# A change to a kernel

A Trainium2 kernel in raw Bass. Each change is traced through the code before it is run; then its result is given, and at the end why.

## The inputs

From the reference program:

~~~python
kernel_name = 'mk_conv_attn_hybrid_d2_conv_nchw1024_r4_29b6e8'
~~~

The reference program's inputs, by name, type and shape:

~~~text
x: float32 [16, 256, 14, 14]
L0_conv_w1: float32 [64, 256, 1, 1]
L0_conv_b1: float32 [64]
L0_conv_g1: float32 [64]
L0_conv_be1: float32 [64]
L0_conv_w2: float32 [64, 64, 3, 3]
L0_conv_b2: float32 [64]
L0_conv_g2: float32 [64]
L0_conv_be2: float32 [64]
L0_conv_w3: float32 [256, 64, 1, 1]
L0_conv_b3: float32 [256]
L0_conv_g3: float32 [256]
L0_conv_be3: float32 [256]
L0_conv_residual_scale: float32 [1]
L1_attn_w_qkv: float32 [256, 768]
L1_attn_w_out: float32 [256, 256]
L1_attn_b_out: float32 [256]
L1_ffn_gate_w: float32 [256, 8]
L1_ffn_gate_b: float32 [8]
L1_ffn_w1: float32 [8, 256, 1024]
L1_ffn_b1: float32 [8, 1024]
L1_ffn_w2: float32 [8, 1024, 256]
L1_ffn_b2: float32 [8, 256]
~~~

## The kernel

This version passes the check below. Parts that the changes do not touch are left out, as marked.

~~~python
from contextlib import ExitStack
import concourse.bass as bass
from concourse import mybir
F32 = mybir.dt.float32
I32 = mybir.dt.int32
FR = mybir.dt.float32r
U32 = mybir.dt.uint32
ALU = mybir.AluOpType
ACT = mybir.ActivationFunctionType
X = mybir.AxisListType.X
B, C, HW, SIDE = 16, 256, 196, 14
TOKENS = B * HW
MID = 64
HALF = HW // 2
TILES = B * 2
CHUNKS = 8
CW = 2 * HW
HEADS, DH = 16, 16
E, FF = 8, 1024
BN_EPS = LN_EPS = 1e-5
COLS = -(-TOKENS // 128)
NONE = E * COLS
ROW = C + E
SLOTS = (2 * TOKENS - E) // 128 + E
W1HI, W1LO, W2HI, W2LO = 0, 2 * FF, 4 * FF, 6 * FF
WSET = 8 * FF
BSET = FF + C
UNITS = 2 * E
UW = 2 * FF
EARLY = 4
LAG = {"in": 0, "norm": 1, "qkv": 2, "soft": 3, "ctx": 4, "out": 5, "norm2": 6}
STEPS = {
# ... lines 33 to 47 left out
ROUTE_LAG = 8
SLOTS_A = B + 9
HOT_LAG = 11
POOL_HALVES = 14
RING = 6
def after(stage, engine, name, i):
    steps = STEPS[stage][engine]
    return i * len(steps) + steps.index(name) + 1
def moe_block(nc, x, w1t, w2t, w3t, norms, res_scale, wqkv, wout, bout, gate_w, gate_b, ew1, ew2, eb, out):
    split_w = nc.dram_tensor("split_weights", [E, 128, 2, 2 * UW], F32, kind="Internal").ap()
    norm_rows = nc.dram_tensor("normalised_rows", [TOKENS + 128, ROW], F32, kind="Internal").ap()
    ctx = ExitStack()
    with ctx:
        def sb(name, shape, dt=F32):
            return ctx.enter_context(nc.sbuf_tensor(name, shape, dt))
        def sem(name):
            return ctx.enter_context(nc.semaphore(name))
# ... lines 65 to 122 left out
        meta = sb("meta", [128, 2])
        raw = [wset[:, a * 3 * UW:a * 3 * UW + UW].bitcast(F32) for a in range(2)]
        part_hi = [wset[:, a * 3 * UW + UW:a * 3 * UW + 2 * UW] for a in range(2)]
        part_lo = [wset[:, a * 3 * UW + 2 * UW:(a + 1) * 3 * UW] for a in range(2)]
        with ExitStack() as scope:
            def mem(name, shape, dt=F32):
                return scope.enter_context(nc.sbuf_tensor(name, shape, dt))
            pad = mem("pad", [128, B * 256], FR)
            mid2 = mem("mid2", [128, TOKENS], FR)
            relu = mem("relu", [128, 2, CW])
            w1s = mem("w1s", [128, 2, 128])
            w2s = mem("w2s", [128, 9, MID])
            w2h = mem("w2h", [128, 9, 2, MID], FR)
            w2l = mem("w2l", [128, 9, 2, MID], FR)
            w3s = mem("w3s", [128, C])
            w3h = mem("w3h", [128, C], FR)
            w3l = mem("w3l", [128, C], FR)
            padrow = scope.enter_context(nc.sbuf_tensor("padrow", [128, ROW], F32))
        with ExitStack() as scope:
            def mem(name, shape):
                return scope.enter_context(nc.sbuf_tensor(name, shape, F32))
            rows = mem("rows", [HALF, RING, 2, ROW])
            tc = mem("tc", [128, 2, 2, HW])
            xh = mem("xh", [HALF, 2, 2, C])
            qe = mem("qe", [HALF, 2, 2 * C])
            qn = mem("qn", [HALF, 2, 2 * C])
            ek = mem("ek", [128, 2, 2, HW])
            vT = mem("vT", [128, 3, 2, HW])
            ekt = mem("ekt", [HALF, 2, 2, C])
            cT = mem("cT", [128, 2, 2, 128])
            pr = mem("pr", [128, 2, 2, C])
            xT2 = mem("xT2", [128, 2, 2, HW])
        xrTh = sb("xrTh", [128, 2, C], FR)
        xrTl = sb("xrTl", [128, 2, C], FR)
        hb = sb("hb", [128, 2, FF])
        hTh = sb("hTh", [128, 2, FF], FR)
        hTl = sb("hTl", [128, 2, FF], FR)
        table_pad = sb("table_pad", [128, NONE + 1])
        yb = sb("yb", [128, 2, C])
        ys = sb("ys", [128, 2, C])
        ps = ctx.enter_context(nc.psum_tensor("ps", [128, 8, 512], F32))
        psT, psX, psQ, psK, psV = (ps[:, n, :] for n in range(5))
        psE, psC, psL = ps[:, 5, :], ps[:, 6, :], ps[:, 7, :]
        s_x = [sem(f"x_loaded{q}") for q in range(4)]
        s_w1 = sem("conv1_weights_loaded")
        s_wc = sem("conv_weights_loaded")
        s_wa = sem("attention_weights_loaded")
        s_const = sem("constants_built")
        s_conv = sem("conv_products")
        s_cst = sem("conv_stats")
        s_fin = sem("conv_coefficients")
        s_ca = sem("conv_applied")
        s_wh = sem("conv_weights_leading")
        s_wl = sem("conv_weights_rest")
        s_ph = sem("conv_input_leading")
        s_pl = sem("conv_input_rest")
        s_pp = sem("conv_input_rest_by_pool")
        s_sp = sem("softplus_steps")
        S = {st: {en: sem(f"{st}_steps_of_{en}") for en in STEPS[st]} for st in STEPS}
        s_rows = [sem(f"normalised_rows_written{a}") for a in range(RING // 2)]
        s_hrow = sem("one_hot_rows")
        s_hcol = sem("one_hot_columns")
        s_tmm = sem("table_products")
        s_tadd = sem("table_added")
        s_ids = sem("row_numbers_picked")
        s_kept = sem("row_numbers_kept")
        s_res = sem("residual_written")
        s_padw = sem("padding_written")
        s_cntp = sem("counts_summed")
        s_tab = sem("table_steps")
        s_raw = [sem(f"matrix_loaded{a}") for a in range(2)]
        s_hi = sem("leading_part_made")
        s_lo = sem("rest_made")
        s_split = [sem(f"matrix_split{a}") for a in range(2)]
        s_w = sem("expert_weights_loaded")
        s_xr = [sem(f"rows_loaded{p}") for p in range(2)]
        s_ws = sem("weight_picked")
        s_meta = sem("row_ends_kept")
        s_eT = sem("rows_turned")
        s_xhi = sem("turned_rows_leading")
        s_xlo = sem("turned_rows_rest")
        s_h = sem("hidden_products")
        s_hb = sem("hidden_biased")
        s_ge = sem("hidden_activated")
        s_hT = sem("hidden_turned")
        s_hhi = sem("turned_hidden_leading")
        s_hlo = sem("turned_hidden_rest")
        s_yp = sem("expert_products")
        s_y1 = sem("expert_biased")
        s_y = sem("expert_rows_ready")
        s_add = sem("rows_added")
        s_go = sem("adding_may_start")
        ps_chunk = lambda c, n=128: ps[0:n, c, 0:CW]
        block = ctx.enter_context(nc.Block())
        def wait_for(eng, stage, engine, name, i):
            if i >= 0:
                eng.wait_ge(S[stage][engine], after(stage, engine, name, i))
        def hot_rows(eng, q, between=None):
            g, k = q // 2, q % 2
            wait_for(eng, "route", "vec", "places", g)
            if q:
                eng.wait_ge(s_tmm, q)
            for t in range(4):
                eng.tensor_scalar(hot_row[:, t, :], iotf[0:HALF, 0:128], place[:, g % 2, 1, k, t:t + 1], None,
                                  ALU.is_equal).then_inc(s_hrow, 1)
                if between:
                    between()
        def hot_cols(eng, q, between=None):
            g, k = q // 2, q % 2
            wait_for(eng, "route", "vec", "places", g)
            if q:
                eng.wait_ge(s_tmm, q)
            for t in range(4):
                eng.tensor_scalar(hot_col[:, t, :], iotf[0:HALF, :], place[:, g % 2, 0, k, t:t + 1],
                                  tokid[:, 4 * g + t:4 * g + t + 1], ALU.is_equal, ALU.mult).then_inc(s_hcol, 1)
                if between:
                    between()
        @block.sync
        def _(sp):
            for q in range(4):
                for k in range(2):
                    sp.dma_start(img[:, 4 * q:4 * q + 4, k * HW:(k + 1) * HW],
                                 x[4 * q:4 * q + 4, k * 128:(k + 1) * 128, :].rearrange("b p n -> p b n")
                                 ).then_inc(s_x[q], 16)
                if q == 0:
                    for m in range(2):
                        sp.dma_start(w1s[:, :, m * MID:(m + 1) * MID],
                                     w1t.rearrange("(k p) m -> p k m", p=128)).then_inc(s_w1, 16)
            sp.dma_start(vecs[:, :, :, :], norms).then_inc(s_wc, 16)
            for h in range(2):
                part = slice(h * MID, (h + 1) * MID)
                sp.dma_start(w2s[part, :, :], w2t.rearrange("y x i o -> i (y x) o")).then_inc(s_wc, 16)
                sp.dma_start(w3s[part, :], w3t).then_inc(s_wc, 16)
            sp.dma_start(rs[:, 0:1], res_scale.rearrange("(a b) -> a b", a=1).to_broadcast([128, 1])).then_inc(s_wc, 16)
            def load_matrix(u):
                if u >= 2:
                    sp.wait_ge(s_lo, u - 1)
                src = ew1[u // 2] if u % 2 == 0 else ew2[u // 2]
                sp.dma_start(raw[u % 2].rearrange("p (k f) -> p k f", k=2 if u % 2 == 0 else 8),
                             src.rearrange("(k p) f -> p k f", p=128)).then_inc(s_raw[u % 2], 16)
            def store_parts(u):
                sp.wait_ge(s_hi, u + 1)
                sp.wait_ge(s_lo, u + 1)
                sp.dma_start(split_w[u // 2, :, u % 2, :],
                             wset[:, (u % 2) * 3 * UW + UW:(u % 2 + 1) * 3 * UW].bitcast(F32)).then_inc(s_split[u % 2], 16)
            load_matrix(0)
            load_matrix(1)
            sp.dma_start(wq[:, :, :], wqkv.rearrange("(k p) n -> p k n", p=128)).then_inc(s_wa, 16)
            sp.dma_start(wo[:, :, :], wout.rearrange("(k p) n -> p k n", p=128)).then_inc(s_wa, 16)
            sp.dma_start(gw[:, :, :], gate_w.rearrange("(k p) n -> p k n", p=128)).then_inc(s_wa, 16)
            for j in range(2):
                sp.dma_start(bo2[:, j, :], bout.rearrange("(a n) -> a n", a=1).to_broadcast([HALF, C])).then_inc(s_wa, 16)
            for j in range(4):
                sp.dma_start(gb[:, j, :], gate_b.rearrange("(a n) -> a n", a=1).to_broadcast([HALF, E])).then_inc(s_wa, 16)
            def load_part(e, n):
                p, w = e % 2, WSET // WPARTS
                if n or e:
                    sp.wait_ge(s_w, LOAD_E * e + 16 * n)
                if n < WPARTS:
                    sp.dma_start(wset[:, p * WSET + n * w:p * WSET + (n + 1) * w].bitcast(F32),
                                 split_w[e].rearrange("p m n -> p (m n)")[:, n * w:(n + 1) * w]).then_inc(s_w, 16)
                else:
                    sp.dma_start(bset[:, p * BSET:(p + 1) * BSET],
                                 eb[e:e + 1, :].to_broadcast([128, BSET])).then_inc(s_w, 16)
            def load_expert(e):
                for n in range(WPARTS + 1):
                    load_part(e, n)
            sp.wait_ge(s_const, NCONST)
            sp.dma_start(norm_rows[TOKENS:TOKENS + 128, :], padrow[:, :]).then_inc(s_padw, 16)
            sp.dma_start(out[TOKENS:TOKENS + 128, :], padrow[:, 0:C]).then_inc(s_padw, 16)
            def split_step(u):
                store_parts(u)
                if u + 2 < UNITS:
                    load_matrix(u + 2)
            for u in range(EARLY):
                split_step(u)
            for n in range(SLOTS_A):
                if n + EARLY < UNITS:
                    split_step(n + EARLY)
                i = n - LAG["out"]
                if 0 <= i < B:
                    wait_for(sp, "out", "vec", "add", i)
                    sp.dma_start(out[i * HW:(i + 1) * HW, :].rearrange("(j p) d -> p j d", p=HALF),
                                 img[0:HALF, i, 0:2 * C].rearrange("p (j d) -> p j d", j=2)).then_inc(s_res, 16)
                if n > ROUTE_LAG and n % 2:
                    g = (n - ROUTE_LAG) // 2
                    wait_for(sp, "route", "vec", "scale", g)
                    wait_for(sp, "norm2", "act", "norm1", 2 * g + 1)
                    at = (2 * g) % RING
                    sp.dma_start(norm_rows[2 * g * HW:(2 * g + 2) * HW, :].rearrange("(j p) d -> p j d", p=HALF),
                                 rows[:, at:at + 2, :, :].rearrange("p i j d -> p (i j) d")
                                 ).then_inc(s_rows[g % (RING // 2)], 16)
                if n == UNITS - EARLY:
                    for a in range(2):
                        sp.wait_ge(s_split[a], 16 * UNITS // 2)
                if UNITS - EARLY <= n <= UNITS - EARLY + WPARTS:
                    load_part(0, n - UNITS + EARLY)
            load_expert(1)
            sp.wait_ge(s_tab, TAB_STEPS)
            ends = [sp.value_load(last_tile[0:1, e - 2:e - 1], min_val=1, max_val=SLOTS) for e in range(2, E)]
            for e in range(2, E):
                sp.wait_ge(s_y1, ends[e - 2])
                load_expert(e)
        @block.gpsimd
        def _(pool):
            count = [0]
            def built(ins):
                ins.then_inc(s_const, 1)
                count[0] += 1
                pool.wait_ge(s_const, count[0])
# ... lines 333 to 336 left out
            built(pool.memset(lt[:, :, :], 1.0))
            built(pool.iota(tokid_i[:, :], pattern=[[HALF, TILES]], base=1, channel_multiplier=1))
            built(pool.iota(iot, pattern=[[1, NONE]], base=0, channel_multiplier=0))
            built(pool.affine_select(out=ident[:, :], in_=ident[:, :], compare_op=ALU.not_equal, fill=1.0,
                                     base=0, pattern=[[-1, 128]], channel_multiplier=1))
            built(pool.affine_select(out=upper[:, :], in_=upper[:, :], compare_op=ALU.is_gt, fill=0.0,
                                     base=0, pattern=[[1, HALF]], channel_multiplier=-1))
            hv = heads[:, :].rearrange("p (h d) -> p h d", d=DH)
            built(pool.affine_select(out=hv, in_=hv, compare_op=ALU.is_ge, fill=0.0,
                                     base=0, pattern=[[-DH, 8], [0, DH]], channel_multiplier=1))
            built(pool.affine_select(out=hv, in_=hv, compare_op=ALU.is_ge, fill=0.0,
                                     base=DH - 1, pattern=[[DH, 8], [0, DH]], channel_multiplier=-1))
            built(pool.affine_select(out=lt[:, :, :], in_=lt[:, :, :], compare_op=ALU.is_ge, fill=0.0,
                                     base=0, pattern=[[1, E], [-1, E]], channel_multiplier=0))
            built(pool.iota(cnti[:, :], pattern=[[0, E]], base=TOKENS + 1, channel_multiplier=1))
            built(pool.tensor_copy(spare[:, :], cnti[:, 0:1]))
            built(pool.tensor_copy(tokid[:, :], tokid_i[:, :]))
            built(pool.tensor_copy(iotf[:, :], iot))
            built(pool.memset(table[:, :], 0.0))
            for j in range(4):
                built(pool.tensor_copy(expert_id[:, j, :], iot[0:HALF, 0:E]))
            for j in range(4):
                built(pool.tensor_scalar(expert_row[:, j, :], expert_id[:, j, :], float(128 * COLS), None, ALU.mult))
            assert count[0] == NCONST
            def split_rest(u):
                a = u % 2
                pool.wait_ge(s_hi, u + 1)
                pool.tensor_tensor(part_lo[a], raw[a], part_hi[a].bitcast(F32), ALU.subtract).then_inc(s_lo, 1)
            pool.wait_ge(s_wh, 2)
            pool.tensor_tensor(w2l[:, :, :, :], w2s[:, :, :].unsqueeze(2).to_broadcast([128, 9, 2, MID]),
                               w2h[:, :, :, :].bitcast(F32), ALU.subtract).then_inc(s_wl, 1)
            pool.tensor_tensor(w3l[:, :], w3s[:, :], w3h[:, :].bitcast(F32), ALU.subtract).then_inc(s_wl, 1)
            for u in range(2):
                split_rest(u)
            pool.wait_ge(s_lo, 2)
            for c in range(1, CHUNKS, 2):
                pool.wait_ge(s_ph, CHUNKS + c + 1)
                pool.wait_ge(s_ca, CHUNKS + c + 1)
                at = mid2[MID:128, c * CW:(c + 1) * CW]
                pool.tensor_tensor(at, relu[MID:128, c % 2, :], at.bitcast(F32), ALU.subtract).then_inc(s_pp, 1)
            pool.wait_ge(s_pp, CHUNKS // 2)
            for u in range(2, EARLY):
                split_rest(u)
            def norm_bias(i):
                wait_for(pool, "norm", "act", "norm1", i)
                t = img[0:HALF, i, 0:2 * C]
                pool.tensor_tensor(t, t, bo2[:, :, :].rearrange("p j d -> p (j d)"), ALU.add).then_inc(S["norm"]["pool"], 1)
            def soft_q(i):
                p = i % 2
                wait_for(pool, "soft", "vec", "qrec", i)
                wait_for(pool, "ctx", "pe", "ctx", i - 2)
                pool.tensor_tensor(qn[:, p, :].rearrange("p (g d) -> p g d", d=DH),
                                   qe[:, p, :].rearrange("p (g d) -> p g d", d=DH),
                                   qr[:, p, 2, :].unsqueeze(2).to_broadcast([HALF, 2 * HEADS, DH]),
                                   ALU.mult).then_inc(S["soft"]["pool"], 1)
            pool.wait_ge(s_wa, 9 * 16)
            for n in range(SLOTS_A):
                if 0 <= n - HOT_LAG < POOL_HALVES:
                    hot_cols(pool, n - HOT_LAG)
                if 0 <= n - LAG["norm"] < B:
                    norm_bias(n - LAG["norm"])
                if 0 <= n - LAG["soft"] < B:
                    soft_q(n - LAG["soft"])
                if n + EARLY < UNITS:
                    split_rest(n + EARLY)
            pool.wait_ge(s_res, 16 * B)
            for a in range(RING // 2):
                pool.wait_ge(s_rows[a], 16 * len(range(a, B // 2, RING // 2)))
            pool.wait_ge(s_padw, 32)
            def gather(i, r):
                pool.wait_ge(s_ids, i + 1)
                if not isinstance(i, int) or i >= 2:
                    pool.wait_ge(s_meta, i - 1)
                    pool.wait_ge(s_eT, i - 1)
                    pool.sem_inc(s_go, 1)
                pool.indirect_dma_start(xr[:, r % 2, :], None, norm_rows,
                                        bass.IndirectOffsetOnAxis(ids[:, r % 4, :], 0)).then_inc(s_xr[r % 2], 16)
            def add_rows(i, r):
                pool.wait_ge(s_y, i + 1)
                pool.wait_ge(s_kept, i + 1)
                if not isinstance(i, int) or i >= 1:
                    pool.wait_ge(s_add, i * 16)
                pool.sem_inc(s_go, 1)
                pool.indirect_dma_start(out, bass.IndirectOffsetOnAxis(ids_add[:, r % 2, :], 0), ys[:, r % 2, :], None,
                                        compute_op=ALU.add).then_inc(s_add, 16)
            def pool_slot(m, r):
                if not isinstance(m, int) or m + 1 < SLOTS:
                    gather(m + 1, r + 1)
                if not isinstance(m, int) or 0 <= m - 2 < SLOTS:
                    add_rows(m - 2, r + 2)
            gather(0, 0)
            for m in range(4):
                pool_slot(m, m)
            with pool.Fori(0, SLOTS // 8 - 1) as g:
                for r in range(8):
                    pool_slot(8 * g + 4 + r, r)
            for m in range(SLOTS - 4, SLOTS + 2):
                pool_slot(m, m % 4)
            pool.wait_ge(s_add, 16 * SLOTS)
        @block.scalar
        def _(act):
            def split_leading(u):
                a = u % 2
                act.wait_ge(s_raw[a], 16 * (u // 2 + 1))
                if u >= 2:
                    act.wait_ge(s_split[a], 16 * (u // 2))
                act.copy(part_hi[a], raw[a]).then_inc(s_hi, 1)
            act.wait_ge(s_wc, 16 * NCW)
            act.copy(w2h[:, :, :, :], w2s[:, :, :].unsqueeze(2).to_broadcast([128, 9, 2, MID])).then_inc(s_wh, 1)
            act.copy(w3h[:, :], w3s[:, :]).then_inc(s_wh, 1)
            for u in range(2):
                split_leading(u)
            def apply(layer, c):
                if layer == 0 and c >= 2:
                    act.wait_ge(s_pl, c - 1)
                elif layer == 1 and c < 2:
                    act.wait_ge(s_pl, CHUNKS - 1 + c)
                elif layer == 1 and c % 2:
                    act.wait_ge(s_pp, c // 2)
                elif layer == 1:
                    act.wait_ge(s_pl, CHUNKS + c // 2)
                act.activation(relu[:, c % 2, :], ps_chunk(c), ACT.Relu, bias=coef[:, layer, 1, 0:1],
                               scale=coef[:, layer, 0, 0:1]).then_inc(s_ca, 1)
            act.wait_ge(s_fin, 1)
            for c in range(CHUNKS):
                apply(0, c)
            act.wait_ge(s_sp, 1)
            act.activation(rs[:, 2:3], rs[:, 1:2], ACT.Exp, scale=-1.0).then_inc(s_sp, 1)
# ... lines 465 to 476 left out
            def in_relu(i):
                p = i % 2
                for k in range(2):
                    wait_for(act, "in", "vec", f"mix{k}", i)
                    act.activation(tc[:, p, k, :], tc[:, p, k, :], ACT.Relu,
                                   bias=coef[:, 2, 1, k:k + 1]).then_inc(S["in"]["act"], 1)
            def in_keep(i):
                wait_for(act, "in", "pe", "turn", i)
                act.copy(img[0:HALF, i, 0:2 * C], psT[0:HALF, :]).then_inc(S["in"]["act"], 1)
            def normalise(stage, which, i, n, out):
                act.wait_ge(S["root"]["vec"], n * len(STEPS["root"]["vec"]))
                for j in range(2):
                    act.activation(out[j], img[0:HALF, i, j * C:(j + 1) * C], ACT.Identity,
                                   scale=sm[:, n % 2, 1, which, j:j + 1],
                                   bias=sm[:, n % 2, 3, which, j:j + 1]).then_inc(S[stage]["act"], 1)
            def norm_norm(i, n):
                wait_for(act, "norm", "pe", "xT", i - 2)
                normalise("norm", 0, i, n, [xh[:, i % 2, j, :] for j in range(2)])
            def norm2_norm(i, n):
                if i >= RING:
                    g = (i - RING) // 2
                    act.wait_ge(s_rows[g % (RING // 2)], 16 * (g // (RING // 2) + 1))
                normalise("norm2", 1, i, n, [rows[:, i % RING, j, 0:C] for j in range(2)])
            def norm_xT(i):
                wait_for(act, "norm", "pe", "xT", i)
                wait_for(act, "qkv", "pe", "k", i - 2)
                act.copy(xT[:, i % 2, :, :].rearrange("p k n -> p (k n)"), psX[:, 0:CW]).then_inc(S["norm"]["act"], 1)
            def soft_v(i):
                wait_for(act, "qkv", "pe", "v", i)
                wait_for(act, "out", "pe", "out", i - 3)
                act.copy(vT[:, i % 3, :, :].rearrange("p k n -> p (k n)"), psV[:, 0:CW]).then_inc(S["soft"]["act"], 1)
# ... lines 508 to 516 left out
            def soft_kT(i):
                p = i % 2
                wait_for(act, "soft", "pe", "kT", i)
                wait_for(act, "ctx", "pe", "ctx", i - 2)
                act.copy(ekt[:, p, :, :].rearrange("p j d -> p (j d)"), psE[0:HALF, :]).then_inc(S["soft"]["act"], 1)
            def ctx_proj(i):
                wait_for(act, "ctx", "pe", "proj", i)
                wait_for(act, "out", "pe", "out", i - 2)
                act.copy(pr[:, i % 2, :, :].rearrange("p k d -> p (k d)"), psE[:, :]).then_inc(S["ctx"]["act"], 1)
            def norm2_xT(i):
                wait_for(act, "norm2", "pe", "xT", i)
                wait_for(act, "norm2", "pe", "logits", i - 2)
                act.copy(xT2[:, i % 2, :, :].rearrange("p k n -> p (k n)"), psL[:, 0:CW]).then_inc(S["norm2"]["act"], 1)
            def route_exp(g):
                wait_for(act, "route", "vec", "sub", g)
                act.activation(rt[:, 0], rt[:, 0], ACT.Exp).then_inc(S["route"]["act"], 1)
            for n in range(SLOTS_A):
# ... lines 534 to 538 left out
                if n >= ROUTE_LAG and n % 2 == 0 and (n - ROUTE_LAG) // 2 < B // 2:
                    route_exp((n - ROUTE_LAG) // 2)
                if n + EARLY < UNITS:
                    split_leading(n + EARLY)
                for stage, do in (("norm", norm_xT), ("norm2", norm2_xT)):
                    if 0 <= n - LAG[stage] < B:
# ... lines 545 to 547 left out
            def pick_ids(i, r):
                column = act.value_load(tbi[0:1, 1, bass.ds(i, 1)], min_val=0, max_val=NONE)
                act.copy(ids[:, r % 4, :], table_ids[:, bass.ds(column, 1)]).then_inc(s_ids, 1)
            def keep_ids(i, r):
                act.wait_ge(s_ids, i + 1)
                if not isinstance(i, int) or i >= 2:
                    act.wait_ge(s_add, 16 * i - 16)
                act.copy(ids_add[:, r % 2, :], ids[:, r % 4, :]).then_inc(s_kept, 1)
            def turned(i, p):
                act.wait_ge(s_eT, i + 1)
                act.copy(xrTh[:, p, :], ps[:, 0, 0:C]).then_inc(s_xhi, 1)
            def gelu(i, p):
                for h in range(2):
                    act.wait_ge(s_hb, 2 * i + h + 1)
                    act.activation(hb[:, p, h * 512:(h + 1) * 512], hb[:, p, h * 512:(h + 1) * 512],
                                   ACT.Gelu).then_inc(s_ge, 1)
            def turned_hidden(i, p):
                for h in range(2):
                    act.wait_ge(s_hT, 2 * i + h + 1)
                    act.copy(hTh[:, p, h * 512:(h + 1) * 512], ps[:, 3 + h, :]).then_inc(s_hhi, 1)
# ... lines 568 to 591 left out
        def _(pe):
# ... lines 593 to 611 left out
            for c in range(CHUNKS):
                for h in range(2):
                    n = 2 * c + h
                    pe.wait_ge(s_ca, CHUNKS + n + 1 if n < 8 else 2 * CHUNKS + n - 7)
                    if c % 2:
                        pe.wait_ge(s_pp, c // 2 + 1)
                    else:
                        pe.wait_ge(s_pl, CHUNKS + c // 2 + 1)
                    for k, w in enumerate((w3h, w3l)):
# ... lines 621 to 683 left out
            def ctx_proj(i):
                p = i % 2
                wait_for(pe, "ctx", "vec", "ctx1", i)
                wait_for(pe, "soft", "act", "kT", min(i + 1, B - 1))
                for h in range(2):
                    last = pe.matmul(psE[:, h * C:(h + 1) * C], cT[:, p, h, :], wo[:, h, :], start=True, stop=True)
                last.then_inc(S["ctx"]["pe"], 1)
            def out_out(i):
                wait_for(pe, "ctx", "act", "proj", i)
                for j in range(2):
                    for h in range(2):
                        last = pe.matmul(psC[0:HALF, j * C:(j + 1) * C], vT[:, i % 3, h, j * HALF:(j + 1) * HALF],
                                         pr[:, i % 2, h, :], start=(h == 0), stop=(h == 1))
                last.then_inc(S["out"]["pe"], 1)
# ... lines 698 to 716 left out
            def route_rank(g):
                wait_for(pe, "route", "vec", "run3", g)
                wait_for(pe, "norm2", "act", "xT", min(2 * g + 3, B - 1))
                pe.matmul(psL[0:HALF, CW + 32:CW + 64], upper[:, :], rt[:, 4].rearrange("p t e -> p (t e)"),
                          start=True, stop=False)
                pe.matmul(psL[0:HALF, CW + 32:CW + 64], ones[:, 0:HALF],
                          run[:, g % 2, 0:4, :].rearrange("p t e -> p (t e)"),
                          start=False, stop=True).then_inc(S["route"]["pe"], 1)
# ... lines 725 to 749 left out
            def x_turn(i, p, late):
                pe.wait_ge(s_xr[p], (i // 2 + 1) * 16 if isinstance(i, int) else late)
                if not isinstance(i, int) or i >= 1:
                    pe.wait_ge(s_xlo, i)
                for k in range(2):
                    last = pe.transpose(ps[:, 0, k * 128:(k + 1) * 128], xr[:, p, k * 128:(k + 1) * 128], ident[:, :])
                last.then_inc(s_eT, 1)
            def products(dst, hi, lo, parts, column, to_rest, width):
                for k in range(parts):
                    for n, (rows_k, rest) in enumerate(((hi, 0), (hi, to_rest), (lo, 0))):
                        last = pe.matmul(dst, rows_k[:, k * 128:(k + 1) * 128], wset[:, bass.ds(column(k) + rest, width)],
                                         start=(k == 0 and n == 0), stop=(k == parts - 1 and n == 2))
                return last
            def expert_of(i):
                return pe.value_load(tbi[0:1, 0, bass.ds(i, 1)], min_val=0, max_val=E - 1)
            def experts_of(g):
                six = pe.value_load(packedi[0:1, bass.ds(g, 1)], min_val=0, max_val=8 ** 6 - 1)
                return [(six >> (3 * n)) & (E - 1) for n in range(6)]
            def hidden(i, p, e):
                off = (e & 1) * WSET
                pe.wait_ge(s_xlo, i + 1)
                for h in range(2):
                    if not isinstance(i, int) or i >= 1:
                        pe.wait_ge(s_hb, 2 * i - 1 + h)
                    products(ps[:, 1 + h, :], xrTh[:, p, :], xrTl[:, p, :], 2,
                             lambda k: off + W1HI + k * FF + h * 512, W1LO - W1HI, 512).then_inc(s_h, 1)
# ... lines 776 to 784 left out
            def expert_out(i, p, e):
                off = (e & 1) * WSET
                pe.wait_ge(s_hlo, 2 * i + 2)
                if not isinstance(i, int) or i >= 1:
                    pe.wait_ge(s_y1, i)
                products(ps[:, 5, 0:C], hTh[:, p, :], hTl[:, p, :], 8,
                         lambda k: off + W2HI + k * C, W2LO - W2HI, C).then_inc(s_yp, 1)
            pe.wait_ge(s_tab, TAB_STEPS)
            def pe_slot(m, p, before=None, e=None, late=None):
                st = isinstance(m, int)
                if before is None:
                    e = expert_of(m - 1) if 0 <= m - 1 < SLOTS else None
                    before = expert_of(m - 2) if m >= 2 else None
                if not st or 0 <= m - 2 < SLOTS:
                    h_turn(m - 2, p)
# ... lines 800 to 818 left out
        def _(dve):
            V, I = nc.vector, s_sp
            done = [0]
            def chain(ins):
                ins.then_inc(s_cst, 1)
                done[0] += 1
                dve.wait_ge(s_cst, done[0])
            def stat(ins):
                ins.then_inc(s_cst, 1)
                done[0] += 1
            def coefficients(m, parts, halves, mult=None):
                P, H = slice(0, parts), slice(0, halves)
# ... lines 831 to 839 left out
                for n in range(3):
                    chain(V.tensor_tensor(t, y, y, ALU.mult))
                    chain(V.scalar_tensor_tensor(out=t, in0=t, scalar=-0.5, in1=v, op0=ALU.mult, op1=ALU.mult))
                    chain(V.scalar_tensor_tensor(out=y, in0=t, scalar=1.5, in1=y, op0=ALU.add, op1=ALU.mult))
                V.tensor_tensor(d, vecs[P, m, 0, H], d, ALU.subtract)
                chain(V.tensor_tensor(coef[P, m, 0, H], y, vecs[P, m, 1, H], ALU.mult))
                chain(V.tensor_tensor(d, d, coef[P, m, 0, H], ALU.mult))
# ... lines 847 to 858 left out
            for c in range(CHUNKS):
# ... lines 860 to 864 left out
                V.tensor_tensor(inside[MID:128], src[MID:128], inside[MID:128].bitcast(F32),
                                ALU.subtract).then_inc(s_pl, 1)
            V.scalar_tensor_tensor(out=rs[:, 1:2], in0=rs[:, 0:1], scalar=-1.0, in1=rs[:, 0:1], op0=ALU.mult,
                                   op1=ALU.max).then_inc(s_sp, 1)
# ... lines 869 to 875 left out
            for c in range(CHUNKS):
                dve.wait_ge(s_ca, CHUNKS + c + 1)
                V.tensor_copy(mid2[:, c * CW:(c + 1) * CW], relu[:, c % 2, :]).then_inc(s_ph, 1)
                if c % 2 == 0:
                    dve.wait_ge(s_ph, CHUNKS + c + 1)
                    at = mid2[MID:128, c * CW:(c + 1) * CW]
                    V.tensor_tensor(at, relu[MID:128, c % 2, :], at.bitcast(F32), ALU.subtract).then_inc(s_pl, 1)
            for c in range(CHUNKS):
                for h in range(2):
# ... lines 885 to 894 left out
            def fill():
                for one in chains:
                    next(one, None)
            def in_mix(i):
                p = i % 2
                wait_for(dve, "in", "pe", "turn", i - 2)
                for k in range(2):
                    V.scalar_tensor_tensor(out=tc[:, p, k, :], in0=img[:, i, (2 + k) * HW:(3 + k) * HW],
                                           scalar=coef[:, 2, 0, k:k + 1], in1=img[:, i, k * HW:(k + 1) * HW],
                                           op0=ALU.mult, op1=ALU.add).then_inc(S["in"]["vec"], 1)
                    fill()
# ... lines 906 to 916 left out
                def root(ins):
                    ins.then_inc(S["root"]["vec"], 1)
                    r[0] += 1
# ... lines 920 to 923 left out
                    wait_for(dve, "norm2", "act", "norm1", n - 2 - LAG["norm2"])
                root(V.tensor_scalar(v, mv[:, W, q, :, 1], LN_EPS, None, ALU.add))
                yield
                dve.wait_ge(S["root"]["vec"], r[0])
                root(V.tensor_scalar(y.bitcast(I32), v.bitcast(I32), 1, -1, ALU.logical_shift_right, ALU.bitwise_xor))
                yield
                dve.wait_ge(S["root"]["vec"], r[0])
                root(V.tensor_scalar(y.bitcast(I32), y.bitcast(I32), MAGIC, None, ALU.add))
                for _ in range(3):
                    yield
                    dve.wait_ge(S["root"]["vec"], r[0])
                    root(V.tensor_tensor(t, y, y, ALU.mult))
                    yield
                    dve.wait_ge(S["root"]["vec"], r[0])
                    root(V.scalar_tensor_tensor(out=t, in0=t, scalar=-0.5, in1=v, op0=ALU.mult, op1=ALU.mult))
                    yield
                    dve.wait_ge(S["root"]["vec"], r[0])
                    root(V.scalar_tensor_tensor(out=y, in0=t, scalar=1.5, in1=y, op0=ALU.add, op1=ALU.mult))
                yield
                dve.wait_ge(S["root"]["vec"], r[0])
                root(V.scalar_tensor_tensor(out=m, in0=mv[:, W, q, :, 0], scalar=-1.0, in1=y,
                                            op0=ALU.mult, op1=ALU.mult))
            def soft_maxes(i):
                p = i % 2
                wait_for(dve, "qkv", "pe", "k", i)
                V.tensor_reduce(kx[:, p, 0, :], psK[:, 0:CW].rearrange("p (h n) -> p h n", h=2), X,
                                ALU.max).then_inc(S["soft"]["vec"], 1)
                fill()
                wait_for(dve, "soft", "vec", "kmax", i)
                V.tensor_scalar(kx[:, p, 1, :], kx[:, p, 0, :], -1.0, None, ALU.mult).then_inc(S["soft"]["vec"], 1)
                fill()
                q = psQ[0:HALF, :].rearrange("p (g d) -> p g d", d=DH)
                V.tensor_reduce(qr[:, p, 0, :], q, X, ALU.max).then_inc(S["soft"]["vec"], 1)
                fill()
                wait_for(dve, "soft", "vec", "qmax", i)
                wait_for(dve, "soft", "pool", "q", i - 2)
                V.tensor_tensor(qe[:, p, :].rearrange("p (g d) -> p g d", d=DH), q,
                                qr[:, p, 0, :].unsqueeze(2).to_broadcast([HALF, 2 * HEADS, DH]),
                                ALU.subtract).then_inc(S["soft"]["vec"], 1)
                fill()
            def soft_sums(i):
                p = i % 2
                wait_for(dve, "soft", "act", "qexp", i)
                V.tensor_reduce(qr[:, p, 1, :], qe[:, p, :].rearrange("p (g d) -> p g d", d=DH), X,
                                ALU.add).then_inc(S["soft"]["vec"], 1)
                fill()
                wait_for(dve, "soft", "vec", "qsum", i)
                V.reciprocal(qr[:, p, 2, :], qr[:, p, 1, :]).then_inc(S["soft"]["vec"], 1)
                fill()
                V.reciprocal(kx[:, p, 3, :], kx[:, p, 2, :]).then_inc(S["soft"]["vec"], 1)
            def ctx_ctx(i):
                p = i % 2
                wait_for(dve, "soft", "vec", "krec", i)
                wait_for(dve, "ctx", "pe", "ctx", i)
                for h in range(2):
                    V.scalar_tensor_tensor(out=cT[:, p, h, :], in0=psC[:, h * 128:(h + 1) * 128],
                                           scalar=kx[:, p, 3, h:h + 1], in1=heads[:, :],
                                           op0=ALU.mult, op1=ALU.mult).then_inc(S["ctx"]["vec"], 1)
            def out_add(i):
                wait_for(dve, "out", "pe", "out", i)
                wait_for(dve, "norm", "pool", "bias", i)
                V.tensor_tensor(img[0:HALF, i, 0:2 * C], psC[0:HALF, :], img[0:HALF, i, 0:2 * C],
                                ALU.add).then_inc(S["out"]["vec"], 1)
            r = [0]
            def over(v, k=E):
                return v.unsqueeze(2).to_broadcast([HALF, 4, k])
            L, one1, one2, both, comb, pos = (rt[:, n] for n in (0, 2, 3, 4, 5, 6))
            def step(name, g, reads=None):
                if reads is not None:
                    wait_for(dve, "route", "vec", reads, g)
                assert after("route", "vec", name, g) == done_r[0] + 1
                done_r[0] += 1
                return S["route"]["vec"], 1
            done_r = [0]
            def route_choose(g):
                v = rv[:, g % 2]
                wait_for(dve, "norm2", "pe", "logits", 2 * g + 1)
                sig = step("bias", g)
                V.tensor_tensor(L, psL[0:HALF, CW:CW + 32].rearrange("p (t e) -> p t e", e=E), gb[:, :, :],
                                ALU.add).then_inc(*sig)
                yield
                sig = step("max", g, "bias")
                V.tensor_reduce(v[:, 0, :], L, X, ALU.max).then_inc(*sig)
                yield
                sig = step("sub", g, "max")
                V.tensor_tensor(L, L, over(v[:, 0, :]), ALU.subtract).then_inc(*sig)
            def route_top(g):
                v = rv[:, g % 2]
                wait_for(dve, "route", "act", "exp", g)
                sig = step("sum", g)
                V.tensor_reduce(v[:, 1, :], L, X, ALU.add).then_inc(*sig)
                yield
                sig = step("rec", g, "sum")
                V.reciprocal(v[:, 2, :], v[:, 1, :]).then_inc(*sig)
                yield
                sig = step("prob", g, "rec")
                V.tensor_tensor(L, L, over(v[:, 2, :]), ALU.mult).then_inc(*sig)
                yield
                for t in range(4):
                    sig = step(f"top{t}", g, "prob" if t == 0 else None)
                    V.max(top[:, t, :], L[:, t, :]).then_inc(*sig)
                yield
                for t in range(4):
                    sig = step(f"at{t}", g, "top3" if t == 0 else None)
                    V.max_index(topi[:, t, :], top[:, t, :], L[:, t, :]).then_inc(*sig)
                sig = step("den", g)
                V.scalar_tensor_tensor(out=v[:, 3, :], in0=top[:, :, 0], scalar=1e-9, in1=top[:, :, 1],
                                       op0=ALU.add, op1=ALU.add).then_inc(*sig)
                yield
                sig = step("atf", g, "at3")
                V.tensor_copy(topf[:, :, :], topi[:, :, 0:2]).then_inc(*sig)
                sig = step("denr", g, "den")
                V.reciprocal(v[:, 4, :], v[:, 3, :]).then_inc(*sig)
                yield
                sig = step("one1", g, "atf")
                V.tensor_tensor(one1, expert_id[:, :, :], over(topf[:, :, 0]), ALU.is_equal).then_inc(*sig)
                sig = step("one2", g)
                V.tensor_tensor(one2, expert_id[:, :, :], over(topf[:, :, 1]), ALU.is_equal).then_inc(*sig)
                yield
                wait_for(dve, "route", "pe", "rank", g - 1)
                sig = step("both", g, "one2")
                V.tensor_tensor(both, one1, one2, ALU.add).then_inc(*sig)
                yield
                def run_step(t, reads):
                    sig = step(f"run{t}", g, reads)
                    dst = run[:, g % 2, t + 1, :] if t < 3 else run[:, (g + 1) % 2, 0, :]
                    V.tensor_tensor(dst, run[:, g % 2, t, :], both[:, t, :], ALU.add).then_inc(*sig)
                run_step(0, "both")
# ... lines 1052 to 1062 left out
            def route_slots(g):
                v = rv[:, g % 2]
                wait_for(dve, "route", "pe", "rank", g)
                wait_for(dve, "norm2", "pe", "logits", min(2 * g + 3, B - 1))
                sig = step("pos", g)
                V.tensor_tensor(pos, psL[0:HALF, CW + 32:CW + 64].rearrange("p (t e) -> p t e", e=E),
                                expert_row[:, :, :], ALU.add).then_inc(*sig)
                yield
                for k, one in enumerate((one1, one2)):
                    sig = step(f"pos{k + 1}", g, "pos")
                    V.tensor_tensor(rt[:, 7 + k], pos, one, ALU.mult).then_inc(*sig)
                yield
                for k in range(2):
                    sig = step(f"slot{k + 1}", g, f"pos{k + 1}")
                    V.tensor_reduce(v[:, 5 + k, :], rt[:, 7 + k], X, ALU.add).then_inc(*sig)
                yield
                sig = step("slots", g, "slot2")
                V.tensor_copy(slot[:, 0], v[:, 5:7, :]).then_inc(*sig)
                yield
                sig = step("column", g, "slots")
                V.tensor_scalar(slot[:, 1], slot[:, 0], 7, None, ALU.logical_shift_right).then_inc(*sig)
                sig = step("row", g)
                V.tensor_scalar(slot[:, 2], slot[:, 0], 127, None, ALU.bitwise_and).then_inc(*sig)
                yield
                if g >= 2:
                    dve.wait_ge(s_tmm, 2 * (g - 1))
                sig = step("places", g, "row")
                V.tensor_copy(place[:, g % 2], slot[:, 1:3]).then_inc(*sig)
            def add_table(q):
                dve.wait_ge(s_tmm, q + 1)
                if q:
                    dve.wait_ge(s_tadd, q)
                V.tensor_tensor(table[:, 0:NONE], psT[:, 0:NONE], table[:, 0:NONE], ALU.add).then_inc(s_tadd, 1)
            tab = [0]
            def link(ins):
                ins.then_inc(s_tab, 1)
                tab[0] += 1
            def tile_table():
# ... lines 1101 to 1131 left out
                dve.wait_ge(s_tab, tab[0])
                link(V.tensor_tensor(tb[:, 3, :], iotf[:, 0:64], tb[:, 2, :], ALU.subtract))
                yield
                dve.wait_ge(s_tab, tab[0])
                link(V.scalar_tensor_tensor(out=tb[:, 3, :], in0=tb[:, 1, :], scalar=float(COLS), in1=tb[:, 3, :],
                                            op0=ALU.mult, op1=ALU.add))
                yield
                dve.wait_ge(s_tab, tab[0])
                link(V.tensor_scalar(tbi[:, 1, :], tb[:, 3, :], float(NONE), None, ALU.min))
                yield
                dve.wait_ge(s_tab, tab[0])
                link(V.tensor_scalar(tb[:, 4, :], tb[:, 1, :], float(E - 1), None, ALU.min))
                yield
                dve.wait_ge(s_tab, tab[0])
                link(V.tensor_copy(tbi[:, 0, :], tb[:, 4, :]))
                yield
                dve.wait_ge(s_tab, tab[0])
                link(V.tensor_copy(tb[:, 0, 2:SLOTS + 2], tb[:, 4, 0:SLOTS]))
                yield
                dve.wait_ge(s_tab, tab[0])
                t5 = tb[:, 0, 0:SLOTS + 4].rearrange("p (g t) -> p g t", t=4)
                N4 = SLOTS // 4
                link(V.tensor_copy(packed[:, 0, 1:N4], t5[:, 1:N4, 0]))
                yield
                dve.wait_ge(s_tab, tab[0])
                for n in range(1, 6):
                    src = t5[:, 1:N4, n] if n < 4 else t5[:, 2:N4 + 1, n - 4]
                    link(V.scalar_tensor_tensor(out=packed[:, n % 2, 1:N4], in0=src, scalar=float(8 ** n),
                                                in1=packed[:, (n + 1) % 2, 1:N4], op0=ALU.mult, op1=ALU.add))
                    yield
                    dve.wait_ge(s_tab, tab[0])
                link(V.tensor_copy(packedi[:, 1:N4], packed[:, 1, 1:N4]))
                yield
                dve.wait_ge(s_tab, tab[0])
                link(V.tensor_tensor(is_expert, tb[:, 4, :].unsqueeze(2).to_broadcast([128, 64, E]),
                                     iotf[:, 0:E].unsqueeze(1).to_broadcast([128, 64, E]), ALU.is_equal))
                yield
                dve.wait_ge(s_tab, tab[0])
            for n in range(SLOTS_A):
                i = {stage: n - LAG[stage] for stage in LAG}
                on = {stage: 0 <= i[stage] < B for stage in LAG}
                g = (n - ROUTE_LAG) // 2
                pair = 0 <= g < B // 2
                if n % 2 == 1 and pair:
                    chains[1] = route_top(g)
                if on["norm"]:
                    wait_for(dve, "in", "act", "keep", i["norm"])
                    stats("norm", 0, i["norm"], n)
                if on["norm2"]:
                    wait_for(dve, "out", "vec", "add", i["norm2"])
                    stats("norm2", 1, i["norm2"], n)
                if on["norm"] or on["norm2"]:
                    chains[0] = inverse_roots(n, 0 if on["norm"] else 1, 2 if on["norm2"] else 1)
                    fill()
                if on["soft"]:
                    soft_maxes(i["soft"])
                if n > HOT_LAG:
                    add_table(n - HOT_LAG - 1)
                    fill()
                if on["out"]:
                    out_add(i["out"])
                    fill()
                if on["in"]:
                    in_mix(i["in"])
                if n % 2 == 0 and g >= 1:
                    chains[1] = route_slots(g - 1)
                for _ in chains[0]:
                    next(chains[1], None)
                if on["ctx"]:
                    ctx_ctx(i["ctx"])
                    fill()
                if n % 2 == 0 and pair:
                    for _ in chains[1]:
                        pass
                    chains[1] = route_choose(g)
                    fill()
                if on["soft"]:
                    soft_sums(i["soft"])
                if n == SLOTS_A - 1:
                    chains[0] = tile_table()
                for _ in chains[1]:
                    next(chains[0], None)
                if 0 <= n - HOT_LAG < B:
                    hot_rows(dve, n - HOT_LAG, fill)
                    if n - HOT_LAG >= POOL_HALVES:
                        hot_cols(dve, n - HOT_LAG, fill)
            for q in range(SLOTS_A - HOT_LAG - 1, B):
                if q > SLOTS_A - HOT_LAG - 1:
                    hot_rows(dve, q, fill)
                    hot_cols(dve, q, fill)
                add_table(q)
            for _ in chains[0]:
                pass
            dve.wait_ge(s_tadd, B)
            link(V.tensor_scalar(table_pad[:, :], table[:, :], 0.0, spare[:, 0:1], ALU.is_equal, ALU.mult))
            dve.wait_ge(s_tab, tab[0])
            link(V.scalar_tensor_tensor(out=table_ids[:, :], in0=table_pad[:, :], scalar=-1.0, in1=table[:, :],
                                        op0=ALU.add, op1=ALU.add))
            assert tab[0] == TAB_STEPS, tab[0]
            def turned_hidden(i, p):
                for h in range(2):
                    dve.wait_ge(s_hhi, 2 * i + h + 1)
                    part = slice(h * 512, (h + 1) * 512)
                    V.tensor_tensor(hTl[:, p, part], ps[:, 3 + h, :], hTh[:, p, part].bitcast(F32),
                                    ALU.subtract).then_inc(s_hlo, 1)
            def turned(i, p, e):
                dve.wait_ge(s_w, e * LOAD_E + LOAD_E)
                dve.wait_ge(s_xhi, i + 1)
                V.tensor_tensor(xrTl[:, p, :], ps[:, 0, 0:C], xrTh[:, p, :].bitcast(F32), ALU.subtract).then_inc(s_xlo, 1)
            def expert_of(i):
                return dve.value_load(tbi[0:1, 0, bass.ds(i, 1)], min_val=0, max_val=E - 1)
            def experts_of(g):
                six = dve.value_load(packedi[0:1, bass.ds(g, 1)], min_val=0, max_val=8 ** 6 - 1)
                return [(six >> (3 * n)) & (E - 1) for n in range(6)]
            def bias_hidden(i, p, e):
                off = (e & 1) * BSET
                for h in range(2):
                    dve.wait_ge(s_h, 2 * i + h + 1)
                    V.tensor_tensor(hb[:, p, h * 512:(h + 1) * 512], ps[:, 1 + h, :],
                                    bset[:, bass.ds(off + h * 512, 512)], ALU.add).then_inc(s_hb, 1)
            def finish(i, p, e):
                off = (e & 1) * BSET
                dve.wait_ge(s_yp, i + 1)
                V.tensor_tensor(yb[:, p, :], ps[:, 5, 0:C], bset[:, bass.ds(off + FF, C)], ALU.add).then_inc(s_y1, 1)
                if not isinstance(i, int) or i >= 2:
                    dve.wait_ge(s_add, i * 16 - 16)
                dve.wait_ge(s_y1, i + 1)
                dve.wait_ge(s_meta, i + 1)
                V.tensor_scalar(ys[:, p, :], yb[:, p, :], meta[:, p:p + 1], None, ALU.mult).then_inc(s_y, 1)
            def keep_row_ends(i, p, late):
                dve.wait_ge(s_xr[p], (i // 2 + 1) * 16 if isinstance(i, int) else late)
                if not isinstance(i, int) or i >= 2:
                    dve.wait_ge(s_y, i - 1)
# ... lines 1265 to 1270 left out
            def vec_slot(m, p, before=None, e=None, now=None, late=None):
                st = isinstance(m, int)
                if before is None:
                    e = expert_of(m - 1) if 0 <= m - 1 < SLOTS else None
                    before = expert_of(m - 2) if m >= 2 else None
                    now = expert_of(m) if m < SLOTS else None
                if not st or 0 <= m - 2 < SLOTS:
                    turned_hidden(m - 2, p)
# ... lines 1279 to 1299 left out
NCONST = 28
WPARTS = 4
LOAD_E = 16 * (WPARTS + 1)
NCW = 6
MAGIC = 0x5F3759DF + 1
TAB_STEPS = 26
_NAMES = ["x", "w1t", "w2t", "w3t", "norms", "res_scale", "wqkv", "wout", "bout", "gate_w", "gate_b", "ew1", "ew2", "eb"]
def kernel(x, L0_conv_w1, L0_conv_b1, L0_conv_g1, L0_conv_be1, L0_conv_w2, L0_conv_b2, L0_conv_g2, L0_conv_be2,
# ... lines 1308 to 1331 left out
    for name, value in zip(_NAMES, values):
        a = np.ascontiguousarray(value)
        arrays[f"in_{name}"] = a
        args.append(nc.dram_tensor(f"in_{name}", a.shape, mybir.dt.from_np(a.dtype), kind="ExternalInput").ap())
    args.append(nc.dram_tensor("out_0", (TOKENS + 128, C), F32, kind="ExternalOutput").ap())
# ... lines 1337 to 1341 left out
~~~

## The check

Each version is built for the chip and then run in the instruction-level simulator with its race detector on. The run must end, and the outputs must be finite and agree with the reference within bounds. A version can fail by a data race, a semaphore race, a deadlock, NaN or inf, wrong values, a read of memory that it has not written, or a refusal by the build. The simulator fills memory that was never written with NaN and refuses most reads of bytes that still belong to an earlier tile. The race detector takes semaphore waits and drains, with what follows from them, as order. Queue order serves between TensorE's matmuls and transposes, except in the row-tile case below; on another engine it does not order a compute instruction's write after an earlier compute instruction's read, whatever the distance. It also counts as data races, when nothing orders them, two engines on one PSUM bank and 32-partition quadrant, reads included; two matmuls from different row tiles of one tiling mode into one bank and quadrant; and two Pool instructions in which different Q7 cores both read or both write the same 16 partitions, the cores being counted from each operand's start partition. A wait on an engine's compute instruction covers its earlier compute instructions. Most reads of SBUF or PSUM bytes last written under another tensor's name are refused, padding included.

## Change 1, to the kernel above

~~~diff
--- before.py
+++ after.py
@@ -397,8 +397,6 @@
                     norm_bias(n - LAG["norm"])
                 if 0 <= n - LAG["soft"] < B:
                     soft_q(n - LAG["soft"])
-                if n + EARLY < UNITS:
-                    split_rest(n + EARLY)
             pool.wait_ge(s_res, 16 * B)
             for a in range(RING // 2):
                 pool.wait_ge(s_rows[a], 16 * len(range(a, B // 2, RING // 2)))
@@ -984,6 +982,10 @@
                 wait_for(dve, "norm", "pool", "bias", i)
                 V.tensor_tensor(img[0:HALF, i, 0:2 * C], psC[0:HALF, :], img[0:HALF, i, 0:2 * C],
                                 ALU.add).then_inc(S["out"]["vec"], 1)
+            def split_rest(u):
+                a = u % 2
+                dve.wait_ge(s_hi, u + 1)
+                V.tensor_tensor(part_lo[a], raw[a], part_hi[a].bitcast(F32), ALU.subtract).then_inc(s_lo, 1)
             r = [0]
             def over(v, k=E):
                 return v.unsqueeze(2).to_broadcast([HALF, 4, k])
@@ -1193,6 +1195,8 @@
                     fill()
                 if on["in"]:
                     in_mix(i["in"])
+                if EARLY <= n - 1 + EARLY < UNITS:
+                    split_rest(n - 1 + EARLY)
                 if n % 2 == 0 and g >= 1:
                     chains[1] = route_slots(g - 1)
                 for _ in chains[0]:
~~~

### Trace

1. Hunks in order.
 - Hunk 1 removes `split_rest(n + EARLY)` from Pool's slot loop: units u = 4..15, `raw`, `part_hi`, `part_lo`, waits on `s_hi`, increments of `s_lo`.
 - Hunk 2 defines a `split_rest` for Vector with the same operands and the same `s_lo`.
 - Hunk 3 calls it after `in_mix`, under `EARLY <= n - 1 + EARLY < UNITS`.

2. Count. UNITS is 16 and EARLY is 4. Pool made u = 4..15 in n = 0..11; Vector now makes u = 4 at n = 1, u = 9 at n = 6 and u = 15 at n = 12. SLOTS_A is 25, so no unit is lost. Pool still makes u = 0..3 before its loop. `s_lo` still ends at 16, so the removed block leaves every wait on it satisfiable.

3. Operands. `part_lo[a]`, `raw[a]` and `part_hi[a]` are slices of `wset` over the same partitions, so the two SBUF inputs start in one quadrant, which the Trainium skill asks of a Vector instruction. No PSUM is touched. The float32r output matches other Vector subtracts such as the one into `hTl`. The names are outer variables, and no space grows. The operands are legal.

4. Could the delay by one slot deadlock? Vector at n = 1 needs `s_hi` 5, from Scalar's `split_leading(4)` at n = 0. That needs `load_matrix(4)` and `store_parts(2)`, both in sync's EARLY loop. Sync at n = 0 waits `s_lo` 5, which Vector gives at n = 1, then loads 6 for Scalar's n = 2. Middle: sync n = 5 waits `s_lo` 10 (Vector n = 6), then loads 11 for Scalar n = 7; Vector n = 6 needs `s_hi` 10, from Scalar n = 5. Last: Vector n = 12 needs `s_hi` 16 from Scalar n = 11, whose matrix 15 is loaded at sync n = 9 after `s_lo` 14 (Vector n = 10). Row stores at sync n = 9 and n = 11 come before Scalar's waits on `s_rows` at n = 12 and n = 14. The printed waits only reach backwards; no cycle appears.

5. Is the buffer free when Vector writes `part_lo[0]` for u = 4? `split_leading(4)` executes `act.wait_ge(s_split[a], 16 * (u // 2))`, that is 32, so store 2 has landed. Store 2 came after `s_lo` 3, which is Pool's u = 2. Vector's `dve.wait_ge(s_hi, u + 1)` inherits this, so the bytes of u = 4 themselves are ordered.

6. `s_lo` now has two incrementing engines. Is Pool's u = 3 always before Vector's u = 4? Vector's wait `s_hi >= 5` leads to `split_leading(4)`, which waits `s_raw[0] >= 48` and `s_split[0] >= 32`. On sync, `split_step(2)` runs `store_parts(2)` with `s_lo >= 3`, then `load_matrix(4)` with `sp.wait_ge(s_lo, u - 1)`, again 3. Only afterwards comes `split_step(3)`, whose `store_parts(3)` waits for 4. The chain to Vector's u = 4 therefore covers Pool's first three increments and not the fourth.

7. Does another wait close it? `s_hi` 5 implies part 3's leading half exists, which permits Pool's u = 3 but does not finish it. Vector's waits before that call at n = 1 concern `keep` and the roots; the first dependence on Pool in the slots is on `norm_bias` or `soft_q`, with `out_add` at n = 5 and `soft_maxes` needing `soft` `q` of i - 2. `s_pp` precedes units 2 and 3 in Pool order. Scalar's `split_leading(5)` would require `s_lo` 4 through `load_matrix(5)`, but Vector needs only `s_hi` 5. Part of Scalar's code, `stats` and `inverse_roots` is left out; no printed line supplies the order.

8. Consequence. With `s_lo` at 3, Pool's subtraction for u = 3 and Vector's for u = 4 may both be open. `store_parts(3)` at `s_lo >= 4` can be met by either increment. If Vector's comes first, sync stores `part_lo[1]` while Pool writes it, and `load_matrix(5)`, also waiting for 4, overwrites `raw[1]` under Pool's read. Before the change all increments came from Pool in one order.

9. Later units: u = 5 needs `s_hi` 6, hence matrix 5 and `s_lo` 4. From there on one engine increments, so the ambiguity sits at the handover, values 4 and 5.

10. Weighing: the wait for 4 in `store_parts(3)` can be satisfied by two unordered increments from different engines. A semaphore race is the expected first report; the data race on unit 3's buffers follows from it. A pass would need an order in the omitted lines. The forecast is failure with a semaphore race.

Verdict before the run: it fails with a semaphore race (chance of passing: 17 in 100).

### Result

The version failed with a semaphore race.

~~~text
SemaphoreRace: DVE (I-7486) increments semaphore 158:rest_made from 4 to 5 and is not ordered after SP (I-99)'s wait for it >= 4, which can be met by Pool (I-440) (incremented it to 4) and also by this update: on hardware the wait may pass after either.
~~~

## Trying a fix

Steps 6 to 8 found this fault: Vector's u = 4 is the message's DVE I-7486, raising `rest_made` from 4 to 5, and Pool I-440 is u = 3. The repair can order Vector's first increment after Pool's fourth; a `s_lo` wait in Vector's `split_rest` supplies it.

~~~diff
--- before.py
+++ after.py
@@ -986,4 +986,5 @@
                 a = u % 2
                 dve.wait_ge(s_hi, u + 1)
+                dve.wait_ge(s_lo, u)
                 V.tensor_tensor(part_lo[a], raw[a], part_hi[a].bitcast(F32), ALU.subtract).then_inc(s_lo, 1)
             r = [0]
~~~

At u = 4 the new wait for 4 follows all four Pool increments, the ones sync's wait counts, so the step to 5 is ordered after them. Pool reaches u = 3 before its slots, and no printed wait there needs Vector's slots, so a deadlock is unlikely. For later units the wait names Vector's own earlier increments. The remaining risk is an order that Pool's removed waits gave to the omitted lines. Chance of passing: 88 in 100.

The patched version passed the check.

The run confirms that the race is gone and that the added wait brings no deadlock; the patched version was not run on a chip. The patch cures the fault. It gives up the overlap of Pool's unit 3 with Vector's unit 4. For later units it waits for Vector's own previous increment, likely more order than needed; no run tested the wait at unit 4 alone.

## Why change 1 failed

The deciding rule is a settled one for a wait for at least a count: an increment that the wait did not count is safe when it is ordered after the wait, or after the increments that the wait counted. Before the change Pool made every increment of `s_lo`, so a count of 4 meant that units 0 to 3 were finished.

A chip could be harmed (not run): the Trainium skill says the engines run in parallel and order only through semaphores. An early pass lets SP store `part_lo[1]` and reload `raw[1]` under Pool's subtraction.

The trace in hindsight. The verdict before the run was right. Step 6 decided it: `load_matrix(4)` waits for u - 1 = 4 - 1 = 3 increments, one short of Pool's four, and step 8 named the wait for 4. The counts of steps 2, 4 and 5 hold on recount. Step 4's "The printed waits only reach backwards" is too strong by slot number, since the same step has sync at n = 0 wait for Vector's n = 1; that there is no deadlock is borne out by the patched version, which keeps these slots.

Step 9 is false in "From there on one engine increments": the 4 that releases matrix 5 may be three from Pool plus one from Vector, so Pool's fourth can still be outstanding.

Step 7 admits left-out lines; the message settles that doubt, since no hidden line gave the missing order. The data race of step 8 was never reported separately; in the patched version Vector's first increment comes after Pool's fourth, so the wait for 4 covers unit 3 and that race is gone too.

To carry over. When some of the increments of one counting semaphore move to another engine, check at the handover value whether the new engine's first increment is ordered after the old engine's last one, or after the waits that count it.
